# A change to a kernel

A Trainium2 kernel in raw Bass. Each change is traced through the code before it is run; then its result is given, and at the end why.

## The inputs

The reference program's inputs, by name, type and shape:

~~~text
x: float32 [32, 64, 1024]
itok_B_0_15: int32 [32]
itok_B_6_15: int32 [32]
L0_cond_W: float32 [1024, 1024]
L0_cond_lora_A: float32 [16, 1024, 16]
L0_cond_lora_B: float32 [16, 16, 1024]
L0_attn_A_log: float32 [1024, 16]
L0_attn_D: float32 [1024]
L0_attn_x_proj_w: float32 [64, 1024]
L0_attn_dt_proj_w: float32 [1024, 32]
L0_attn_dt_proj_b: float32 [1024]
L0_cond2_base_weight: float32 [1024, 1024]
L0_cond2_base_bias: float32 [1024]
L0_cond2_lora_A_w: float32 [32, 16, 1024]
L0_cond2_lora_B_w: float32 [32, 1024, 16]
L0_ffn_router_w: float32 [4, 1024]
L0_ffn_A: float32 [4, 16, 1024]
L0_ffn_B: float32 [4, 1024, 16]
~~~

## The kernel

This version passes the check below. Parts that the changes do not touch are left out, as marked.

~~~python
import concourse.bass as bass
from concourse import mybir
from contextlib import ExitStack
P = 128
BATCHES, STEPS, D = 32, 64, 1024
R = 16
GROUPS = 8
GB_ = BATCHES // GROUPS
T = GB_ * STEPS
TT = T // P
K = D // P
DTR = 32
E = 4
EM = E * R
HS = R // 2
UNIT = HS * P
UNITS = 4
QT = 32
NQ = T // QT
LAG = 3
NDA, NH, NHC, NDT = 2, 2, 4, 4
LORA2_SCALE = 16.0 / 16.0 ** 0.5
JOBS = {(j, u): [] for j in range(K) for u in range(UNITS)}
# ... lines 24 to 49 left out
LATE = {("dtz", i) for i in range(K + 2) if i != K} | {("Bst", 0)}
BANK, LAST_JOB = {}, {}
# ... lines 52 to 58 left out
OF_PREVIOUS = {"mid", "h2T", "mid2", "gate", "gm", "out"}
OF_NEXT = {"xT", "xr", "cond", "xproj", "Bst"}
def layer_kernel(nc, x, ids1, ids2, W, loraA, loraB, A_log, Dw, xproj_w, dtproj_w, dtproj_b,
                 W2, bias2, lora2A, lora2B, router_w, expA, expB, out):
    fp32, fr, i32 = mybir.dt.float32, mybir.dt.float32r, mybir.dt.int32
    ALU, ACT, AX = mybir.AluOpType, mybir.ActivationFunctionType, mybir.AxisListType
    DynSlice = bass.DynSlice
    ctx = ExitStack()
    with ctx:
        def sb(name, shape, dt=fp32):
            return ctx.enter_context(nc.sbuf_tensor(name, shape, dt))
        def sem(name):
            return ctx.enter_context(nc.semaphore(name))
# ... lines 72 to 74 left out
        own_rank = sb("own_rank", [P, TT, GB_ * R])
        use_hi = sb("use_hi", [P, 1])
        use_lo = sb("use_lo", [P, 1])
        before = sb("before", [P, E, E])
        idx = sb("idx", [1, 2, BATCHES], i32)
        Wsb = sb("Wsb", [P, K, D])
        negA = sb("negA", [P, K, R])
        Dsb = sb("Dsb", [P, K])
        xprojT = sb("xprojT", [P, K, 2 * DTR])
        dtprojT = sb("dtprojT", [DTR + 1, D])
        FT = sb("FT", [P, K, EM + E])
        G2 = sb("G2", [P, K, EM + E + GB_ * R])
        cF = sb("cF", [P, EM + E])
        bias_sb = sb("bias_sb", [P, K])
        expBT = sb("expBT", [EM, D])
        xin = sb("xin", [P, 4, TT, 2 * P])
        xT = sb("xT", [P, K, T])
        GA = sb("GA", [P, K, GB_ * R])
        GBA2 = sb("GBA2", [P, D])
        B2g = sb("B2g", [P, K, GB_ * R])
        FB = sb("FB", [P, EM + E])
        low = sb("low", [P, T])
        u = sb("u", [P, K, T])
        dtin = sb("dtin", [DTR + 1, T])
        BC = sb("BC", [2 * DTR, T])
        Bhl = sb("Bhl", [P, 2, NQ * R], fr)
        Bst = sb("Bst", [P, NQ * R], fr)
        Bd = sb("Bd", [P, NQ, R, QT], fr)
        Cb = sb("Cb", [P, UNITS, UNIT])
        x1 = sb("x1", [P, TT, D])
        x1T = sb("x1T", [P, K, T])
        h2m = sb("h2m", [P, TT, GB_ * R])
        mids = sb("mids", [P, TT, EM + E])
# ... lines 108 to 116 left out
        Du = sb("Du", [P, 4, T])
        parts = sb("parts", [P, 2, T], fr)
        stack = sb("stack", [P, 2, P // QT, TT, P], fr)
        dA = sb("dA", [P, NDA, GB_ * HS * STEPS])
        h = sb("h", [P, NH, UNIT])
        hC = sb("hC", [P, NHC, UNIT])
        xres = sb("xres", [P, 2, TT, P])
        W2c = [x1T[:, 0:4, :].rearrange("p k t -> p (k t)"), x1T[:, 4:8, :].rearrange("p k t -> p (k t)"),
               x1[:, 0, :], x1[:, 1, :]]
        G_n = h[0:EM + E, 1, :]
        hCf = hC[:, :, :].rearrange("p a c -> p (a c)")
        xproj_n = hCf[0:2 * DTR, 0:D]
        F_n = hCf[0:EM + E, D:2 * D]
        expB_n = hCf[:, 2 * D:2 * D + K * EM].rearrange("p (k m) -> p k m", k=K)
        dtproj_n = hCf[:, 2 * D + K * EM:2 * D + K * EM + K * DTR].rearrange("p (k m) -> p k m", k=K)
        dBx = [ctx.enter_context(nc.psum_tensor(f"dBx{i}", [P, UNIT], fp32)) for i in range(2)]
        yp = [ctx.enter_context(nc.psum_tensor(f"yp{i}", [P, 512], fp32)) for i in range(2)]
        jb = [ctx.enter_context(nc.psum_tensor(f"jb{i}", [P, 512], fp32)) for i in range(2)]
        parts_scratch = nc.dram_tensor("parts_scratch", [2, 2, QT, P // QT, T], fp32, kind="Internal").ap()
        c_scratch = nc.dram_tensor("c_scratch", [GROUPS, UNITS, UNIT], fp32, kind="Internal").ap()
        s_idx, s_W0, s_W1, s_par, s_setw, s_F = map(sem, ["idx_in", "W0_in", "W1_in", "params_in", "proj_in", "F_in"])
        s_W2 = [sem(f"W2c{i}_in") for i in range(4)]
        xin_in = [sem(f"xin{i}_in") for i in range(4)]
        ga_in, gb_in, a2_in, b2_in = map(sem, ["ga_in", "gb_in", "a2_in", "b2_in"])
        stack_in = [sem("stack0_in"), sem("stack1_in")]
        xres_in = [sem("xres0_in"), sem("xres1_in")]
        parts_out = sem("parts_out")
        cscr_out = sem("c_scratch_out")
        C_in = [sem(f"C{i}_in") for i in range(UNITS)]
        out_done = [sem("out0_done"), sem("out1_done")]
        s_cst, s_cstv, s_neg = map(sem, ["consts_made", "consts_made_dve", "negA_made"])
        set_full, set_taken, gt_full, gt_taken = map(sem, ["setup_full", "setup_taken", "gt_full", "gt_taken"])
        full, taken = {}, {}
        for _n in ["dtz", "x1T", "dtxT", "xT", "xr", "cond", "mid", "h2T", "gm", "out", "xproj", "Bst", "A2T", "FB"]:
            full[_n], taken[_n] = sem(_n + "_full"), sem(_n + "_taken")
        per_group = {"dtz": K, "x1T": K, "dtxT": K, "xT": 4, "cond": K, "out": 4, "A2T": 2}
        h2_raw, h2_masked, gated = sem("h2_raw"), sem("h2_masked"), sem("gated")
        sp_step, dtx_made, Du_made, hi_made = map(sem, ["softplus_step", "dtx_made", "Du_made", "hi_made"])
        bc_made, b_step, Bd_made = map(sem, ["bc_made", "b_step", "Bd_made"])
        gate_step, gate_exp = sem("gate_step"), sem("gate_exp")
        dA_made, dBx_full, h_made, hC_made, sum_done, x1_made = map(
            sem, ["dA_made", "dBx_full", "h_made", "hC_made", "sum_done", "x1_made"])
        pe_passed, sp_passed = sem("pe_passed"), sem("sp_passed")
        block = ctx.enter_context(nc.Block())
        def wait(eng, s, value):
            if not isinstance(value, int) or value > 0:
                eng.wait_ge(s, value)
        def wait_alone(eng, passed, *waits):
            for s, v in zip(waits[::2], waits[1::2]):
                wait(eng, s, v)
                eng.sem_inc(passed, 1)
        def nth(name, G, i):
            return per_group.get(name, 1) * G + i + 1
        def group_of(name, G):
            return G - 1 if name in OF_PREVIOUS else G + 1 if name in OF_NEXT else G
        def jobs_of(G, j, un):
            first, last = isinstance(G, int) and G == 0, isinstance(G, int) and G == GROUPS - 1
            for name, i in JOBS[j, un]:
                if first and (name in OF_PREVIOUS or (name == "x1T" and i < 0)):
                    continue
                if last and (name in OF_NEXT or (name in ("dtz", "dtxT") and i >= K)):
                    continue
                yield name, i, group_of(name, G)
        def groups(eng, body):
            body(0)
            with eng.Fori(1, GROUPS - 1) as G:
                body(G)
            body(GROUPS - 1)
        x_tok = x.rearrange("b s d -> (b s) d").rearrange("(g tt p) d -> g p tt d", tt=TT, p=P)
        out_tok = out.rearrange("b s d -> (b s) d").rearrange("(g tt p) d -> g p tt d", tt=TT, p=P)
        def of_group(ap, G):
            return ap[G] if isinstance(G, int) else ap[DynSlice(G, 1)].rearrange("o p tt d -> (o p) tt d")
        def load_x(eng, G, i):
            wait(eng, taken["xT"], 4 * (G - 1) + i + 1)
            eng.dma_start(xin[:, i, :, :], of_group(x_tok, G)[:, :, 2 * P * i:2 * P * (i + 1)]).then_inc(xin_in[i], 16)
        @block.sync
        def _(sp_e):
            def load_adapters(G, which, table, dst, s):
                for b in range(GB_):
                    v = sp_e.value_load(idx[0:1, which, DynSlice(G * GB_ + b, 1)], min_val=0, max_val=table.shape[0] - 1)
                    sp_e.dma_start(dst(b), table[DynSlice(v, 1)].rearrange(
                        "o (k p) r -> p (o k) r" if table.shape[1] == D else "o r d -> (o r) d",
                        **({"p": P} if table.shape[1] == D else {}))).then_inc(s, 16)
            def load_lora_a(G):
                wait_alone(sp_e, sp_passed, full["xr"], G)
                load_adapters(G, 0, loraA, lambda b: GA[:, :, R * b:R * (b + 1)], ga_in)
            def load_lora_b(G):
                wait_alone(sp_e, sp_passed, full["cond"], K * G)
                load_adapters(G, 0, loraB, lambda b: GBA2[R * b:R * (b + 1), :], gb_in)
            def load_lora2(G):
                wait_alone(sp_e, sp_passed, full["A2T"], 2 * G)
                load_adapters(G, 1, lora2A, lambda b: GBA2[64 + R * b:64 + R * (b + 1), :], a2_in)
                wait_alone(sp_e, sp_passed, full["FB"], G)
                load_adapters(G, 1, lora2B, lambda b: B2g[:, :, R * b:R * (b + 1)], b2_in)
            def put_stack(g, i):
                t, par = K * g + i, i % 2
                for hl, made in enumerate([hi_made, taken["dtxT"]]):
                    wait_alone(sp_e, sp_passed, made, t + 1, stack_in[par], 32 * (K // 2 * g + i // 2))
                    sp_e.dma_start(parts_scratch[par, hl].rearrange("p a t -> a p t"),
                                   parts[:, hl, :].bitcast(fp32)).then_inc(parts_out, 16)
                wait_alone(sp_e, sp_passed, parts_out, 32 * (t + 1), dBx_full, UNITS * (t - 1))
                for hl in range(2):
                    sp_e.dma_start(
                        stack[64 * hl:64 * (hl + 1), par, :, :, :].bitcast(fp32).rearrange("p a tt d -> p (a tt d)"),
                        parts_scratch[par, hl].rearrange("p a t -> p (a t)").unsqueeze(0).to_broadcast([2, QT, P // QT * T]))\
                        .then_inc(stack_in[par], 16)
            def load_xres(G, j, t):
                wait(sp_e, x1_made, t - 1)
                sp_e.dma_start(xres[:, j % 2, :, :], of_group(x_tok, G)[:, :, P * j:P * (j + 1)])\
                    .then_inc(xres_in[j % 2], 16)
            def put_c(G):
                wait(sp_e, bc_made, 3 * G + 3)
                dst = c_scratch[G] if isinstance(G, int) else c_scratch[DynSlice(G, 1)].rearrange("o a c -> (o a) c")
                for hh in range(2):
                    for p in range(2):
                        sp_e.dma_start(
                            dst[2 * hh + p].rearrange("(b n t) -> n b t", b=2, n=HS),
                            BC[48 + HS * hh:48 + HS * (hh + 1), p * P:(p + 1) * P].rearrange("n (b t) -> n b t", b=2))\
                            .then_inc(cscr_out, 16)
            def spread_c(G, un):
                if un == 0:
                    wait(sp_e, cscr_out, 64 * G + 64)
                wait(sp_e, hC_made, UNITS * K * G - UNITS + un + 1)
                src = c_scratch[G] if isinstance(G, int) else c_scratch[DynSlice(G, 1)].rearrange("o a c -> (o a) c")
                sp_e.dma_start(Cb[:, un, :], src[un:un + 1, :].to_broadcast([P, UNIT])).then_inc(C_in[un], 16)
            def store(G, i):
                wait_alone(sp_e, sp_passed, taken["out"], 4 * G + i + 1)
                tt, half = i // 2, i % 2
                sp_e.dma_start(of_group(out_tok, G)[:, tt, half * 512:(half + 1) * 512], obuf[:, i % 2, :])\
                    .then_inc(out_done[i % 2], 16)
            sp_e.dma_start(idx[0:1, 0, :], ids1.rearrange("(o n) -> o n", o=1)).then_inc(s_idx, 16)
            sp_e.dma_start(idx[0:1, 1, :], ids2.rearrange("(o n) -> o n", o=1)).then_inc(s_idx, 16)
            for i in range(4):
                load_x(sp_e, 0, i)
            sp_e.dma_start(xproj_n, xproj_w).then_inc(s_setw, 16)
            sp_e.dma_start(dtproj_n, dtproj_w.rearrange("(k p) r -> p k r", p=P)).then_inc(s_setw, 16)
            sp_e.dma_start(negA[:, :, :], A_log.rearrange("(k p) n -> p k n", p=P)).then_inc(s_par, 16)
            sp_e.dma_start(dtprojT[DTR:DTR + 1, :], dtproj_b.rearrange("(o n) -> o n", o=1)).then_inc(s_par, 16)
            for dst, src in ((Dsb, Dw), (bias_sb, bias2)):
                sp_e.dma_start(dst[:, :], src.rearrange("(k p) -> p k", p=P),
                               allow_slow_non_contiguous=True).then_inc(s_par, 16)
            sp_e.dma_start(F_n[0:EM, :], expA.rearrange("e r d -> (e r) d")).then_inc(s_F, 16)
            sp_e.dma_start(F_n[EM:EM + E, :], router_w).then_inc(s_F, 16)
            for e in range(E):
                sp_e.dma_start(expB_n[:, :, R * e:R * (e + 1)], expB[e].rearrange("(k p) r -> p k r", p=P))\
                    .then_inc(s_F, 16)
            for half in range(2):
                sp_e.dma_start(Wsb[:, :, half * 512:(half + 1) * 512],
                               W.rearrange("(k p) o -> p k o", p=P)[:, :, half * 512:(half + 1) * 512]).then_inc((s_W0, s_W1)[half], 16)
                if half == 0:
                    sp_e.wait_ge(s_idx, 32)
                    load_lora_a(0)
                    load_lora_b(0)
            for k in range(K):
                wait(sp_e, gt_full, k - 3)
                sp_e.dma_start(W2c[k % 4], W2[P * k:P * (k + 1), :]).then_inc(s_W2[k % 4], 16)
                if k == 3:
                    put_c(0)
            put_stack(0, 0)
            for un in range(UNITS):
                spread_c(0, un)
            def body(G):
                last = isinstance(G, int) and G == GROUPS - 1
                first = isinstance(G, int) and G == 0
                for j in range(K):
                    t = K * G + j
                    for un in range(UNITS):
                        if un == 0:
                            if j:
                                load_xres(G, j - 1, t - 1)
                            elif not first:
                                load_xres(G - 1, K - 1, t - 1)
                        if (j, un) == (0, 0) and not last:
# ... lines 290 to 314 left out
        def _(pool):
            made = 0
            def step(ins):
                nonlocal made
                made += 1
                ins.then_inc(s_cst, 1)
                pool.wait_ge(s_cst, made)
            def select(view, pattern, base, cm, op=ALU.not_equal, fill=1.0):
                step(pool.affine_select(out=view, in_=view, compare_op=op, fill=fill, base=base,
                                        pattern=pattern, channel_multiplier=cm))
            step(pool.memset(ident[:, :], 0.0))
            select(ident[:, :], [[-1, P]], 0, 1)
            step(pool.memset(own_batch[:, :], 1.0))
            v = own_batch[:, :].rearrange("p (b t) -> p b t", b=GB_)
            select(v, [[-R, GB_], [0, STEPS]], 0, 1, ALU.is_ge, 0.0)
            select(v, [[R, GB_], [0, STEPS]], R - 1, -1, ALU.is_ge, 0.0)
            step(pool.memset(own_rank[:, :, :], 0.0))
            for b in range(GB_):
                step(pool.memset(own_rank[STEPS * (b % 2):STEPS * (b % 2 + 1), b // 2, R * b:R * (b + 1)], 1.0))
            step(pool.memset(diag32[:, :], 0.0))
            for q in range(4):
                select(diag32[QT * q:QT * (q + 1), :], [[-1, QT]], 0, 1)
            step(pool.memset(before[:, :, :], 1.0))
            select(before[:, :, :], [[1, E], [-1, E]], 0, 0, ALU.is_gt, 0.0)
            for q in range(4):
                step(pool.memset(use_hi[QT * q:QT * (q + 1), :], float(q % 2 == 0)))
                step(pool.memset(use_lo[QT * q:QT * (q + 1), :], float(q % 2 == 1)))
            step(pool.memset(dtin[DTR:DTR + 1, :], 1.0))
            def make_dtx(t, i):
                pool.wait_ge(taken["dtz"], t + 1)
                wait(pool, full["dtxT"], t)
                pool.tensor_tensor(dtx[:, :], dt[:, i % NDT, :], u[:, i % K, :], ALU.mult).then_inc(dtx_made, 1)
            pool.wait_ge(taken["cond"], K)
            make_dtx(0, 0)
            make_dtx(1, 1)
            def body(G):
                for j in range(K):
                    for un in range(UNITS):
                        s = UNITS * (K * G + j) + un
                        pool.wait_ge(h_made, s + 1)
                        wait(pool, sum_done, s - NHC + 1)
                        if j == 0:
                            pool.wait_ge(C_in[un], 16 * G + 16)
                        pool.tensor_tensor(
                            hC[:, un % NHC, :].rearrange("p (n b t) -> p b n t", n=HS, b=2),
                            h[:, un % NH, :].rearrange("p (b n t) -> p b n t", n=HS, b=2),
                            Cb[:, un, :].rearrange("p (b n t) -> p b n t", n=HS, b=2), ALU.mult).then_inc(hC_made, 1)
                        for name, i, g in jobs_of(G, j, un - 1) if un else ():
                            if name == "dtz" and i != K:
                                make_dtx(K * g + i, i)
                        for name, i, g in jobs_of(G, j, un):
                            if (name, i) == ("dtz", K):
                                pool.wait_ge(taken["cond"], K * (g + 2))
                                make_dtx(K * g + i, i)
            groups(pool, body)
        @block.scalar
        def _(act):
            def softplus_parts(t, i, bank):
                act.wait_ge(full["dtz"], t + 1)
                wait(act, taken["dtz"], t)
                b = sp[:, :]
                act.activation(b, jb[bank][:, 0:T], ACT.Abs).then_inc(sp_step, 1)
                act.wait_ge(sp_step, 3 * t + 1)
                act.activation(b, b, ACT.Exp, scale=-1.0).then_inc(sp_step, 1)
                act.wait_ge(sp_step, 3 * t + 2)
                act.activation(b, b, ACT.Ln, bias=1.0).then_inc(sp_step, 1)
                wait(act, sum_done, UNITS * (t - 3))
                act.activation(Du[:, i % 4, :], u[:, i % K, :], ACT.Copy, scale=Dsb[:, i % K:i % K + 1]).then_inc(Du_made, 1)
            def decays(G, j, half, part):
                q = 2 * (K * G + j) + half
                if part == 0:
                    act.wait_ge(taken["dtz"], K * G + j + 1)
                    wait(act, h_made, 2 * (q - NDA) + 2)
                for n in range(4 * part, 4 * part + 4):
                    act.activation(
                        dA[:, half % NDA, :].rearrange("p (b n t) -> p b n t", b=GB_, n=HS)[:, :, n, 1:STEPS],
                        dt[:, j % NDT, :].rearrange("p (b t) -> p b t", b=GB_)[:, :, 1:STEPS],
                        ACT.Exp, scale=negA[:, j, HS * half + n:HS * half + n + 1]).then_inc(dA_made, 1)
            def job(name, i, g, bank):
                psum = jb[bank]
                if name == "dtz":
                    return softplus_parts(K * g + i, i, bank)
                if name in ("xr", "mid", "gate", "out"):
                    return
                if name == "mid2":
                    act.wait_ge(gate_step, GATE_STEPS * g + 2)
                    act.activation(gate[:, 1, :], gate[:, 0, :], ACT.Exp).then_inc(gate_exp, 1)
                    return
                act.wait_ge(full[name], nth(name, g, i))
                if name == "dtxT":
                    t = K * g + i
                    wait(act, parts_out, 32 * t)
                    act.activation(parts[:, 0, :], psum[:, 0:T], ACT.Copy).then_inc(hi_made, 1)
                elif name == "x1T":
                    act.activation(x1T[:, i % K, :], psum[:, 0:T], ACT.Copy).then_inc(taken[name], 1)
                elif name == "xT":
                    act.activation(xT[:, 2 * i:2 * i + 2, :].rearrange("p k t -> p (k t)"), psum[:, :], ACT.Copy)\
                        .then_inc(taken[name], 1)
                elif name == "cond":
                    wait(act, dtx_made, K * (g - 1) + i + 1)
                    wait(act, Du_made, K * (g - 1) + i + 1)
                    act.activation(u[:, i, :], psum[:, 0:T], ACT.Copy).then_inc(taken[name], 1)
                elif name == "xproj":
                    wait(act, cscr_out, 64 * g)
                    for s in out_done:
                        wait(act, s, 32 * (g - 1))
                    act.activation(dtin[0:DTR, :], psum[0:DTR, 0:T], ACT.Copy).then_inc(bc_made, 1)
                    act.activation(BC[DTR:2 * DTR, :], psum[DTR:2 * DTR, 0:T], ACT.Copy).then_inc(bc_made, 1)
                    act.activation(
                        B4[DTR:2 * DTR, :].rearrange("p (q a t) -> p q a t", q=NQ, a=4),
                        psum[DTR:2 * DTR, 0:T].rearrange("p (q t) -> p q t", q=NQ).unsqueeze(2)
                        .to_broadcast([DTR, NQ, 4, QT]), ACT.Copy).then_inc(bc_made, 1)
                elif name == "Bst":
                    act.activation(Bhl[:, 0, :], psum[:, 0:NQ * R], ACT.Copy).then_inc(b_step, 1)
                elif name == "A2T":
                    act.activation(G2[:, 4 * i:4 * i + 4, EM + E:], psum[:, 0:256].rearrange("p (k m) -> p k m", k=4),
                                   ACT.Copy).then_inc(taken[name], 1)
                elif name == "FB":
                    act.activation(FB[64:P, :], psum[64:P, 0:EM + E], ACT.Copy).then_inc(taken[name], 1)
                elif name == "h2T":
                    act.activation(low[64:P, :], psum[0:64, 0:T], ACT.Copy).then_inc(taken[name], 1)
                elif name == "gm":
                    act.activation(gm[:, :], psum[0:EM, 0:T], ACT.Copy).then_inc(taken[name], 1)
            act.add_instruction(mybir.InstLoadActFuncSet(name=nc.get_next_instruction_name(), act_func_set_id=LN_EXP_TABLES))
            act.wait_ge(s_par, 64)
            act.activation(negA[:, :, :], negA[:, :, :], ACT.Exp).then_inc(s_neg, 1)
            act.wait_ge(s_neg, 1)
            act.mul(negA[:, :, :], negA[:, :, :], -1.0).then_inc(s_neg, 1)
            act.wait_ge(s_neg, 2)
            act.wait_ge(s_cstv, 1)
            act.wait_ge(set_full, 1)
            act.activation(xprojT[:, :, :].rearrange("p k m -> p (k m)"), jb[0][:, :], ACT.Copy).then_inc(set_taken, 1)
            for i in range(2):
                act.wait_ge(set_full, 2 + i)
                act.activation(dtprojT[0:DTR, 512 * i:512 * (i + 1)], jb[1 - i][0:DTR, :], ACT.Copy).then_inc(set_taken, 1)
            for i in range(4):
                job("xT", i, 0, (i + 1) % 2)
            for i in range(2):
                act.wait_ge(set_full, 4 + i)
                act.activation(FT[:, 4 * i:4 * i + 4, :].rearrange("p k m -> p (k m)"), jb[1 - i][:, 0:4 * (EM + E)], ACT.Copy)\
                    .then_inc(set_taken, 1)
            for i in range(2):
                act.wait_ge(set_full, 6 + i)
                act.activation(expBT[:, 512 * i:512 * (i + 1)], jb[1 - i][0:EM, :], ACT.Copy).then_inc(set_taken, 1)
            for o in range(K):
                job("cond", o, 0, o % 2)
            job("xproj", 0, 0, 0)
            job("dtz", 0, 0, 1)
            job("Bst", 0, 0, 0)
# ... lines 464 to 468 left out
            for i in range(2):
                act.activation(G_n[:, 512 * i:512 * (i + 1)], yp[i][0:EM + E, :], ACT.Copy).then_inc(gt_taken, 1)
            for i in range(2):
                act.wait_ge(set_full, 8 + i)
                act.activation(G2[:, 4 * i:4 * i + 4, 0:EM + E], jb[i][:, 0:4 * (EM + E)].rearrange("p (k m) -> p k m", k=4),
                               ACT.Copy).then_inc(set_taken, 1)
            act.wait_ge(set_full, 10)
            act.activation(cF[:, :], jb[0][:, 0:EM + E], ACT.Copy).then_inc(set_taken, 1)
            def body(G):
                last = isinstance(G, int) and G == GROUPS - 1
# ... lines 479 to 497 left out
        def _(dve):
            def step_size(t, i, bank):
                dve.wait_ge(sp_step, 3 * t + 3)
                wait(dve, dA_made, R * (t - NDT + 1))
                dve.scalar_tensor_tensor(dt[:, i % NDT, :], jb[bank][:, 0:T], 0.0, sp[:, :], ALU.max, ALU.add)\
                    .then_inc(taken["dtz"], 1)
            def add_residual(G, j, t):
                dve.wait_ge(sum_done, UNITS * (t + 1))
                dve.wait_ge(xres_in[j % 2], 16 * (K // 2 * G + j // 2 + 1))
                if j == 0:
                    wait(dve, taken["out"], 4 * G)
                dve.tensor_tensor(x1[:, :, P * j:P * (j + 1)], yp[j % 2][:, 0:T].rearrange("p (tt d) -> p tt d", tt=TT),
                                  xres[:, j % 2, :, :], ALU.add).then_inc(x1_made, 1)
            def b_diagonals(G, un):
                dve.wait_ge(b_step, 4 * G + 4)
                half, p = un // 2, un % 2
                of = [P, NQ // 2, HS, QT]
                dve.tensor_tensor(
                    Bd[:, NQ // 2 * p:NQ // 2 * (p + 1), HS * half:HS * (half + 1), :],
                    Bst[:, :].bitcast(fp32).rearrange("p (q n) -> p q n", q=NQ)
                    [:, NQ // 2 * p:NQ // 2 * (p + 1), HS * half:HS * (half + 1)].unsqueeze(3).to_broadcast(of),
                    diag32[:, :].unsqueeze(1).unsqueeze(1).to_broadcast(of), ALU.mult).then_inc(Bd_made, 1)
            def te(i):
                return gate[:, i, :].rearrange("p (a e) -> p a e", a=TT)
            def ee(i):
                return beats[:, i, :].rearrange("p (a e f) -> p (a e) f", e=E, f=E)
            def gating(g, second):
                n = 6 if second else 0
                def link(ins):
                    nonlocal n
                    n += 1
                    ins.then_inc(gate_step, 1)
                    dve.wait_ge(gate_step, GATE_STEPS * g + n)
# ... lines 531 to 563 left out
            def job(name, i, g, bank):
                if name == "gate":
                    return gating(g, True)
                psum = jb[bank]
                if name == "dtz":
                    return step_size(K * g + i, i, bank)
                if name == "dtxT":
                    t = K * g + i
                    dve.wait_ge(hi_made, t + 1)
                    dve.tensor_tensor(parts[:, 1, :], psum[:, 0:T], parts[:, 0, :].bitcast(fp32), ALU.subtract)\
                        .then_inc(taken[name], 1)
                elif name == "xr":
                    dve.wait_ge(full[name], g + 1)
                    dve.tensor_tensor(low[0:64, :], psum[0:64, 0:T], own_batch[0:64, :], ALU.mult).then_inc(taken[name], 1)
                elif name == "Bst":
                    dve.wait_ge(b_step, 4 * g + 1)
                    dve.tensor_tensor(Bhl[:, 1, :], psum[:, 0:NQ * R], Bhl[:, 0, :].bitcast(fp32), ALU.subtract)\
                        .then_inc(b_step, 1)
                    dve.wait_ge(b_step, 4 * g + 2)
                    dve.tensor_scalar(Bst[:, :], Bhl[:, 0, :].bitcast(fp32), use_hi[:, :], None, ALU.mult).then_inc(b_step, 1)
                    dve.wait_ge(b_step, 4 * g + 3)
                    dve.scalar_tensor_tensor(Bst[:, :], Bhl[:, 1, :].bitcast(fp32), use_lo[:, :], Bst[:, :].bitcast(fp32),
                                             ALU.mult, ALU.add).then_inc(b_step, 1)
                elif name == "mid":
                    dve.wait_ge(h2_raw, g + 1)
                    dve.tensor_tensor(h2m[:, :, :], psum[:, 0:TT * G2W].rearrange("p (a c) -> p a c", a=TT)[:, :, EM + E:],
                                      own_rank[:, :, :], ALU.mult).then_inc(h2_masked, 1)
                elif name == "mid2":
                    dve.wait_ge(full["mid"], g + 1)
                    dve.tensor_tensor(mids[:, :, :], psum[:, 0:TT * G2W].rearrange("p (a c) -> p a c", a=TT)[:, :, 0:EM + E],
                                      cF[:, :].unsqueeze(1).to_broadcast([P, TT, EM + E]), ALU.add).then_inc(taken["mid"], 1)
                    dve.wait_ge(taken["mid"], g + 1)
                    gating(g, False)
                elif name == "out":
                    dve.wait_ge(full[name], 4 * g + i + 1)
                    if i >= 2:
                        wait(dve, out_done[i % 2], 16 * (2 * g + 1))
                    tt, half = i // 2, i % 2
                    dve.tensor_tensor(obuf[:, i % 2, :], psum[:, :], x1[:, tt, half * 512:(half + 1) * 512], ALU.add)\
                        .then_inc(taken[name], 1)
            for i in range(NDA):
                last = dve.memset(dA[:, i, :].rearrange("p (b n t) -> p (b n) t", b=GB_, n=HS)[:, :, 0:1], 0.0)
            last.then_inc(s_cstv, 1)
            dve.wait_ge(s_cst, CONSTS)
            job("xr", 0, 0, 1)
            job("dtz", 0, 0, 1)
            job("Bst", 0, 0, 0)
            for un in range(UNITS):
                b_diagonals(0, un)
            job("dtz", 1, 0, 1)
            job("dtxT", 0, 0, 0)
            def body(G):
                first, final = (isinstance(G, int) and G == g for g in (0, GROUPS - 1))
                for j in range(K):
                    t = K * G + j
                    for un in range(UNITS):
# ... lines 620 to 627 left out
                        dve.wait_ge(dA_made, R * t + HS * (half + 1))
                        wait(dve, hC_made, s - NH + 1)
                        dve.tensor_tensor_scan(h[:, un % NH, :], dA[:, half % NDA, UNIT * p:UNIT * (p + 1)], dBx[un % 2][:, :],
                                               0.0, ALU.mult, ALU.add).then_inc(h_made, 1)
                        if j == K - 1 and not final:
                            b_diagonals(G + 1, un)
                        for name, i, g in jobs_of(G, j, un - 1) if un else ():
                            if (name, i) in LATE:
                                job(name, i, g, BANK[name, i])
# ... lines 637 to 647 left out
        def _(pe):
            tenant = {}
            def mm(o, lhsT, rhs, start, stop, **kw):
                return pe.matmul(o, lhsT, rhs, start=start, stop=stop, **kw)
            def tr(o, in_, n, first=0):
                return pe.matmul(o, in_, ident[first:first + n, first:first + n], is_transpose=True, start=True, stop=True)
            def job(name, i, g, bank):
                operand = {"Bst": (bc_made, 3 * g + 3), "A2T": (a2_in, 64 * g + 64),
                           "h2T": (h2_masked, g + 1), "gm": (gated, g + 1)}.get(name, ())
                if name == "gate":
                    return
                if name == "mid2":
                    psum = jb[bank]
                    pe.wait_ge(taken["h2T"], g + 1)
                    pe.wait_ge(taken["FB"], g + 1)
                    for tt in range(TT):
                        last = mm(psum[:, G2W * tt:G2W * tt + EM + E], low[64:P, P * tt:P * (tt + 1)], FB[64:P, :],
                                  False, True, skip_group_check=True)
                    last.then_inc(full["mid"], 1)
                    return
                if operand:
                    wait_alone(pe, pe_passed, *tenant.get(bank, ()), *operand)
                elif bank in tenant:
                    wait(pe, *tenant[bank])
                tenant[bank] = (taken[name], nth(name, g, i))
                psum = jb[bank]
                if name == "dtz":
                    pe.wait_ge(bc_made, 3 * (g if i < K else g + 1) + 1)
                    last = mm(psum[:, 0:T], dtprojT[:, P * (i % K):P * (i % K + 1)], dtin[:, :], True, True)
                elif name == "dtxT":
                    pe.wait_ge(dtx_made, K * g + i + 1)
                    for tt in range(TT):
                        last = tr(psum[:, P * tt:P * (tt + 1)], dtx[:, P * tt:P * (tt + 1)], P)
                elif name == "x1T":
                    pe.wait_ge(x1_made, K * g + i + 1)
                    for tt in range(TT):
                        last = tr(psum[:, P * tt:P * (tt + 1)], x1[:, tt, P * (i % K):P * (i % K + 1)], P)
                elif name == "xT":
                    pe.wait_ge(xin_in[i], 16 * (g + 1))
                    for a in range(2):
                        for tt in range(TT):
                            c = (a * TT + tt) * P
                            last = tr(psum[:, c:c + P], xin[:, i, tt, P * a:P * (a + 1)], P)
                elif name == "xr":
                    pe.wait_ge(taken["xT"], 4 * g + 4)
                    pe.wait_ge(ga_in, 64 * g + 64)
                    for k in range(K):
                        last = mm(psum[0:64, 0:T], GA[:, k, :], xT[:, k, :], k == 0, k == K - 1)
                elif name == "cond":
                    for k in range(K):
                        mm(psum[:, 0:T], Wsb[:, k, P * i:P * (i + 1)], xT[:, k, :], k == 0, False)
                    if i == 0:
                        pe.wait_ge(taken["xr"], g + 1)
                        pe.wait_ge(gb_in, 64 * g + 64)
                    last = mm(psum[:, 0:T], GBA2[0:64, P * i:P * (i + 1)], low[0:64, :], False, True)
                elif name == "xproj":
                    pe.wait_ge(taken["cond"], K * g + K)
                    for k in range(K):
                        last = mm(psum[0:2 * DTR, 0:T], xprojT[:, k, :], u[:, k, :], k == 0, k == K - 1)
                    tenant[bank] = (bc_made, 3 * g + 3)
                elif name == "Bst":
                    for q in range(NQ):
                        last = pe.matmul(psum[:, R * q:R * (q + 1)], B4[DTR:DTR + R, P * q:P * (q + 1)],
                                         ident[DTR:DTR + R, DTR:DTR + R], is_transpose=True, start=True, stop=True)
                    tenant[bank] = (b_step, 4 * g + 2)
                elif name == "A2T":
                    for a in range(4):
                        k = 4 * i + a
                        last = tr(psum[:, 64 * a:64 * (a + 1)], GBA2[64:P, P * k:P * (k + 1)], 64, 64)
                elif name == "FB":
                    pe.wait_ge(b2_in, 64 * g + 64)
                    for k in range(K):
                        last = mm(psum[64:P, 0:EM + E], B2g[:, k, :], FT[:, k, :], k == 0, k == K - 1)
                elif name == "mid":
                    pe.wait_ge(taken["x1T"], K * g + K)
                    pe.wait_ge(taken["A2T"], 2 * g + 2)
# ... lines 724 to 728 left out
                    return
                elif name == "h2T":
                    for tt in range(TT):
                        last = tr(psum[0:64, P * tt:P * (tt + 1)], h2m[:, tt, :], P)
                elif name == "gm":
                    for tt in range(TT):
                        last = tr(psum[0:EM, P * tt:P * (tt + 1)], gmT[:, tt, :], P)
# ... lines 736 to 740 left out
            def b_times_dtx(G, j, un):
# ... lines 742 to 745 left out
                if j == 0:
                    pe.wait_ge(Bd_made, UNITS * G + un + 1)
                wait(pe, h_made, s - 1)
                for b in range(2):
                    for a in range(2):
# ... lines 751 to 756 left out
            def sum_states(G, j, un):
# ... lines 758 to 760 left out
                if un == 0:
                    wait(pe, x1_made, t - 1)
                y = yp[j % 2][:, P * p:P * (p + 1)]
                for n in range(HS):
# ... lines 765 to 771 left out
                last.then_inc(sum_done, 1)
            def set_up(bank, n):
                wait(pe, set_taken, n)
            pe.wait_ge(s_cst, CONSTS)
            pe.wait_ge(s_setw, 32)
# ... lines 777 to 779 left out
            for i in range(2):
                set_up(1 - i, i)
                for a in range(4):
                    last = tr(jb[1 - i][0:DTR, P * a:P * (a + 1)], dtproj_n[:, 4 * i + a, :], P)
                last.then_inc(set_full, 1)
            tenant[1], tenant[0] = (set_taken, 2), (set_taken, 3)
            for i in range(4):
                job("xT", i, 0, (i + 1) % 2)
            pe.wait_ge(s_F, 96)
            n = EM + E
            for i in range(2):
                wait(pe, taken["xT"], 3 + i)
                for a in range(4):
                    last = tr(jb[1 - i][:, n * a:n * (a + 1)], F_n[:, P * (4 * i + a):P * (4 * i + a + 1)], n)
                last.then_inc(set_full, 1)
            for i in range(2):
                set_up(1 - i, 4 + i)
                for a in range(4):
                    last = tr(jb[1 - i][0:EM, P * a:P * (a + 1)], expB_n[:, 4 * i + a, :], P)
                last.then_inc(set_full, 1)
            tenant[1], tenant[0] = (set_taken, 6), (set_taken, 7)
            job("xr", 0, 0, 1)
            pe.wait_ge(s_W0, 16)
            for o in range(K):
                if o == 4:
                    pe.wait_ge(s_W1, 16)
                job("cond", o, 0, o % 2)
            pe.wait_ge(s_par, 64)
            job("xproj", 0, 0, 0)
            def times_W2(k):
                pe.wait_ge(s_W2[k % 4], 16 * (k // 4 + 1))
                for c in range(2):
                    last = mm(yp[c][0:n, :], FT[:, k, :], W2c[k % 4][:, 512 * c:512 * (c + 1)], k == 0, k == K - 1)
                last.then_inc(gt_full, 1)
            times_W2(0)
            job("dtz", 0, 0, 1)
            times_W2(1)
            job("Bst", 0, 0, 0)
# ... lines 818 to 824 left out
            for i in range(2):
                for a in range(4):
                    last = tr(jb[i][:, n * a:n * (a + 1)], G_n[:, P * (4 * i + a):P * (4 * i + a + 1)], n)
                last.then_inc(set_full, 1)
            wait(pe, set_taken, 8)
            for k in range(K):
                last = mm(jb[0][:, 0:n], bias_sb[:, k:k + 1].to_broadcast([P, P]), FT[:, k, :], k == 0, k == K - 1)
            last.then_inc(set_full, 1)
            pe.wait_ge(set_taken, 10)
            def body(G):
                first = isinstance(G, int) and G == 0
# ... lines 836 to 850 left out
            G = GROUPS - 1
# ... lines 852 to 861 left out
LN_EXP_TABLES = 6
GATE_STEPS = 10
DECAYS_FIRST = (1, 2, 3)
G2W = EM + E + GB_ * R
CONSTS = 26
_INS = ['x', 'itok_B_0_15', 'itok_B_6_15', 'L0_cond_W', 'L0_cond_lora_A', 'L0_cond_lora_B', 'L0_attn_A_log', 'L0_attn_D',
        'L0_attn_x_proj_w', 'L0_attn_dt_proj_w', 'L0_attn_dt_proj_b', 'L0_cond2_base_weight', 'L0_cond2_base_bias',
        'L0_cond2_lora_A_w', 'L0_cond2_lora_B_w', 'L0_ffn_router_w', 'L0_ffn_A', 'L0_ffn_B']
def kernel(**inputs):
# ... lines 871 to 876 left out
    for name in _INS:
        a = _np.ascontiguousarray(inputs[name])
        arrays[f"in_{name}"] = a
        args.append(nc.dram_tensor(f"in_{name}", a.shape, _mybir.dt.from_np(a.dtype), kind="ExternalInput").ap())
    o = nc.dram_tensor("out_0", (BATCHES, STEPS, D), _mybir.dt.float32, kind="ExternalOutput").ap()
# ... lines 882 to 885 left out
~~~

## The check

Each version is built for the chip and then run in the instruction-level simulator with its race detector on. The run must end, and the outputs must be finite and agree with the reference within bounds. A version can fail by a data race, a semaphore race, a deadlock, NaN or inf, wrong values, a read of memory that it has not written, or a refusal by the build. The simulator fills memory that was never written with NaN and refuses most reads of bytes that still belong to an earlier tile. The race detector takes semaphore waits and drains, with what follows from them, as order. Queue order serves between TensorE's matmuls and transposes, except in the row-tile case below; on another engine it does not order a compute instruction's write after an earlier compute instruction's read, whatever the distance. It also counts as data races, when nothing orders them, two engines on one PSUM bank and 32-partition quadrant, reads included; two matmuls from different row tiles of one tiling mode into one bank and quadrant; and two Pool instructions in which different Q7 cores both read or both write the same 16 partitions, the cores being counted from each operand's start partition. A wait on an engine's compute instruction covers its earlier compute instructions. Most reads of SBUF or PSUM bytes last written under another tensor's name are refused, padding included.

## Change 1, to the kernel above

~~~diff
--- before.py
+++ after.py
@@ -81,7 +81,7 @@
         negA = sb("negA", [P, K, R])
         Dsb = sb("Dsb", [P, K])
         xprojT = sb("xprojT", [P, K, 2 * DTR])
-        dtprojT = sb("dtprojT", [DTR + 1, D])
+        dtprojT = sb("dtprojT", [3 * DTR + 2, D], fr)
         FT = sb("FT", [P, K, EM + E])
         G2 = sb("G2", [P, K, EM + E + GB_ * R])
         cF = sb("cF", [P, EM + E])
@@ -95,7 +95,7 @@
         FB = sb("FB", [P, EM + E])
         low = sb("low", [P, T])
         u = sb("u", [P, K, T])
-        dtin = sb("dtin", [DTR + 1, T])
+        dtin = sb("dtin", [3 * DTR + 2, T], fr)
         BC = sb("BC", [2 * DTR, T])
         Bhl = sb("Bhl", [P, 2, NQ * R], fr)
         Bst = sb("Bst", [P, NQ * R], fr)
@@ -123,6 +123,8 @@
         xres = sb("xres", [P, 2, TT, P])
         W2c = [x1T[:, 0:4, :].rearrange("p k t -> p (k t)"), x1T[:, 4:8, :].rearrange("p k t -> p (k t)"),
                x1[:, 0, :], x1[:, 1, :]]
+        b_raw = h[0:1, 0, :]
+        b_part = [stack[0:1, i, :, :, :].rearrange("p a tt d -> p (a tt d)") for i in range(2)]
         G_n = h[0:EM + E, 1, :]
         hCf = hC[:, :, :].rearrange("p a c -> p (a c)")
         xproj_n = hCf[0:2 * DTR, 0:D]
@@ -141,6 +143,7 @@
         stack_in = [sem("stack0_in"), sem("stack1_in")]
         xres_in = [sem("xres0_in"), sem("xres1_in")]
         parts_out = sem("parts_out")
+        s_bias, b_split, w_hi, dtin_hi, dtin_lo = map(sem, ["bias_in", "bias_split", "w_hi", "dtin_hi", "dtin_lo"])
         cscr_out = sem("c_scratch_out")
         C_in = [sem(f"C{i}_in") for i in range(UNITS)]
         out_done = [sem("out0_done"), sem("out1_done")]
@@ -251,7 +254,7 @@
             sp_e.dma_start(xproj_n, xproj_w).then_inc(s_setw, 16)
             sp_e.dma_start(dtproj_n, dtproj_w.rearrange("(k p) r -> p k r", p=P)).then_inc(s_setw, 16)
             sp_e.dma_start(negA[:, :, :], A_log.rearrange("(k p) n -> p k n", p=P)).then_inc(s_par, 16)
-            sp_e.dma_start(dtprojT[DTR:DTR + 1, :], dtproj_b.rearrange("(o n) -> o n", o=1)).then_inc(s_par, 16)
+            sp_e.dma_start(b_raw, dtproj_b.rearrange("(o n) -> o n", o=1)).then_inc(s_par, 16)
             for dst, src in ((Dsb, Dw), (bias_sb, bias2)):
                 sp_e.dma_start(dst[:, :], src.rearrange("(k p) -> p k", p=P),
                                allow_slow_non_contiguous=True).then_inc(s_par, 16)
@@ -267,6 +270,9 @@
                     sp_e.wait_ge(s_idx, 32)
                     load_lora_a(0)
                     load_lora_b(0)
+            sp_e.wait_ge(b_split, 2)
+            for i in range(2):
+                sp_e.dma_start(dtprojT[3 * DTR + i:3 * DTR + i + 1, :].bitcast(fp32), b_part[i].bitcast(fp32)).then_inc(s_bias, 16)
             for k in range(K):
                 wait(sp_e, gt_full, k - 3)
                 sp_e.dma_start(W2c[k % 4], W2[P * k:P * (k + 1), :]).then_inc(s_W2[k % 4], 16)
@@ -339,7 +345,7 @@
             for q in range(4):
                 step(pool.memset(use_hi[QT * q:QT * (q + 1), :], float(q % 2 == 0)))
                 step(pool.memset(use_lo[QT * q:QT * (q + 1), :], float(q % 2 == 1)))
-            step(pool.memset(dtin[DTR:DTR + 1, :], 1.0))
+            step(pool.memset(dtin[3 * DTR:, :].bitcast(fp32), 1.0))
             def make_dtx(t, i):
                 pool.wait_ge(taken["dtz"], t + 1)
                 wait(pool, full["dtxT"], t)
@@ -418,7 +424,8 @@
                     wait(act, cscr_out, 64 * g)
                     for s in out_done:
                         wait(act, s, 32 * (g - 1))
-                    act.activation(dtin[0:DTR, :], psum[0:DTR, 0:T], ACT.Copy).then_inc(bc_made, 1)
+                    act.activation(dtin[0:DTR, :], psum[0:DTR, 0:T], ACT.Copy).then_inc(dtin_hi, 1)
+                    act.activation(dtin[DTR:2 * DTR, :], psum[0:DTR, 0:T], ACT.Copy).then_inc(bc_made, 1)
                     act.activation(BC[DTR:2 * DTR, :], psum[DTR:2 * DTR, 0:T], ACT.Copy).then_inc(bc_made, 1)
                     act.activation(
                         B4[DTR:2 * DTR, :].rearrange("p (q a t) -> p q a t", q=NQ, a=4),
@@ -437,6 +444,7 @@
                     act.activation(gm[:, :], psum[0:EM, 0:T], ACT.Copy).then_inc(taken[name], 1)
             act.add_instruction(mybir.InstLoadActFuncSet(name=nc.get_next_instruction_name(), act_func_set_id=LN_EXP_TABLES))
             act.wait_ge(s_par, 64)
+            act.activation(b_part[0], b_raw, ACT.Copy).then_inc(b_split, 1)
             act.activation(negA[:, :, :], negA[:, :, :], ACT.Exp).then_inc(s_neg, 1)
             act.wait_ge(s_neg, 1)
             act.mul(negA[:, :, :], negA[:, :, :], -1.0).then_inc(s_neg, 1)
@@ -446,7 +454,8 @@
             act.activation(xprojT[:, :, :].rearrange("p k m -> p (k m)"), jb[0][:, :], ACT.Copy).then_inc(set_taken, 1)
             for i in range(2):
                 act.wait_ge(set_full, 2 + i)
-                act.activation(dtprojT[0:DTR, 512 * i:512 * (i + 1)], jb[1 - i][0:DTR, :], ACT.Copy).then_inc(set_taken, 1)
+                for row in (0, 2 * DTR):
+                    act.activation(dtprojT[row:row + DTR, 512 * i:512 * (i + 1)], jb[1 - i][0:DTR, :], ACT.Copy).then_inc(w_hi, 1)
             for i in range(4):
                 job("xT", i, 0, (i + 1) % 2)
             for i in range(2):
@@ -575,6 +584,10 @@
                 elif name == "xr":
                     dve.wait_ge(full[name], g + 1)
                     dve.tensor_tensor(low[0:64, :], psum[0:64, 0:T], own_batch[0:64, :], ALU.mult).then_inc(taken[name], 1)
+                elif name == "xproj":
+                    dve.wait_ge(dtin_hi, g + 1)
+                    dve.tensor_tensor(dtin[2 * DTR:3 * DTR, :], psum[0:DTR, 0:T], dtin[0:DTR, :].bitcast(fp32), ALU.subtract)\
+                        .then_inc(dtin_lo, 1)
                 elif name == "Bst":
                     dve.wait_ge(b_step, 4 * g + 1)
                     dve.tensor_tensor(Bhl[:, 1, :], psum[:, 0:NQ * R], Bhl[:, 0, :].bitcast(fp32), ALU.subtract)\
@@ -605,7 +618,15 @@
                 last = dve.memset(dA[:, i, :].rearrange("p (b n t) -> p (b n) t", b=GB_, n=HS)[:, :, 0:1], 0.0)
             last.then_inc(s_cstv, 1)
             dve.wait_ge(s_cst, CONSTS)
+            dve.wait_ge(b_split, 1)
+            dve.tensor_tensor(b_part[1], b_raw, b_part[0].bitcast(fp32), ALU.subtract).then_inc(b_split, 1)
+            for i in range(2):
+                c = slice(512 * i, 512 * (i + 1))
+                dve.wait_ge(w_hi, 2 * i + 2)
+                dve.tensor_tensor(dtprojT[DTR:2 * DTR, c], jb[1 - i][0:DTR, :], dtprojT[0:DTR, c].bitcast(fp32), ALU.subtract)\
+                    .then_inc(set_taken, 1)
             job("xr", 0, 0, 1)
+            job("xproj", 0, 0, 0)
             job("dtz", 0, 0, 1)
             job("Bst", 0, 0, 0)
             for un in range(UNITS):
@@ -668,11 +689,13 @@
                 if operand:
                     wait_alone(pe, pe_passed, *tenant.get(bank, ()), *operand)
                 elif bank in tenant:
-                    wait(pe, *tenant[bank])
+                    for s, v in zip(tenant[bank][::2], tenant[bank][1::2]):
+                        wait(pe, s, v)
                 tenant[bank] = (taken[name], nth(name, g, i))
                 psum = jb[bank]
                 if name == "dtz":
                     pe.wait_ge(bc_made, 3 * (g if i < K else g + 1) + 1)
+                    pe.wait_ge(dtin_lo, (g if i < K else g + 1) + 1)
                     last = mm(psum[:, 0:T], dtprojT[:, P * (i % K):P * (i % K + 1)], dtin[:, :], True, True)
                 elif name == "dtxT":
                     pe.wait_ge(dtx_made, K * g + i + 1)
@@ -704,7 +727,7 @@
                     pe.wait_ge(taken["cond"], K * g + K)
                     for k in range(K):
                         last = mm(psum[0:2 * DTR, 0:T], xprojT[:, k, :], u[:, k, :], k == 0, k == K - 1)
-                    tenant[bank] = (bc_made, 3 * g + 3)
+                    tenant[bank] = (bc_made, 3 * g + 3, dtin_lo, g + 1)
                 elif name == "Bst":
                     for q in range(NQ):
                         last = pe.matmul(psum[:, R * q:R * (q + 1)], B4[DTR:DTR + R, P * q:P * (q + 1)],
@@ -805,6 +828,7 @@
                     pe.wait_ge(s_W1, 16)
                 job("cond", o, 0, o % 2)
             pe.wait_ge(s_par, 64)
+            pe.wait_ge(s_bias, 32)
             job("xproj", 0, 0, 0)
             def times_W2(k):
                 pe.wait_ge(s_W2[k % 4], 16 * (k // 4 + 1))
~~~

### Trace

1. Hunks in order.
- `dtprojT` becomes [98, 1024] float32r; `dtin` becomes [98, 256] float32r.
- New views: `b_raw` = `h[0:1, 0, :]`; `b_part[i]` = partition 0 of `stack` slot i, 4·2·128 = 1024 elements.
- New semaphores `s_bias`, `b_split`, `w_hi`, `dtin_hi`, `dtin_lo`.
- The bias DMA lands in `b_raw`, still on `s_par`.
- Sync waits `b_split` ≥ 2, then two DMAs write `dtprojT` rows 96, 97 on `s_bias`.
- Pool sets `dtin[96:98]` to 1.0 through an fp32 view.
- ScalarE "xproj": the first copy increments `dtin_hi`; a new copy into `dtin[32:64]` increments `bc_made`.
- ScalarE copies `b_raw` to `b_part[0]`, increments `b_split`.
- ScalarE setup writes `dtprojT` rows 0:32 and 64:96, increments `w_hi` in place of `set_taken`.
- VectorE gains an "xproj" job: reads `psum[0:32, 0:T]`, writes `dtin[64:96]`, increments `dtin_lo`.
- VectorE prologue: `b_part[1]`, `dtprojT[32:64]` with `set_taken`, and `job("xproj", 0, 0, 0)`.
- TensorE: tenant waits come in pairs; "dtz" waits `dtin_lo`; the "xproj" tenant adds `dtin_lo`; a wait on `s_bias` ≥ 32.

2. Shapes and space. Both grown tensors keep their bytes per partition: 4096 and 1024; only the partition count grows, to 98 of 128. The "dtz" matmul contracts 98 rows, both operands float32r from partition 0, output 128 × 256 fp32 in one bank. Row pairing: hi·hi (0:32), weight lo·`dtin` hi (32:64), weight hi·`dtin` lo (64:96), bias hi and lo against ones (96, 97). The pairing sums to the original product less the lo·lo term.

3. Operand legality. `dtin[96:98]` starts at partition 96, a quadrant start, and it replaces one `step`, so `CONSTS = 26` holds. The VectorE subtracts each take one PSUM input and one SBUF input, both from partition 0; the bias subtract takes two SBUF inputs, both at partition 0, so the same quadrant. Outputs start at 0, 32 or 64. The two new DMAs use fp32 views on both sides, so no cast is asked of the Sync queue. Whether an fp32-view memset or DMA may feed a float32r matmul operand, the Trainium skill does not say; a refusal here stays an open, minor risk.

4. Bias chain. `s_par` still gets four DMAs (negA, bias, `Dsb`, `bias_sb`) = 64. `act.wait_ge(s_par, 64)` precedes the read of `b_raw`. `b_split` goes 1 (ScalarE), then VectorE waits 1, increments to 2, then Sync waits 2: each increment is chained behind the last. Is `h` slot 0 overwritten early? The first scan into `h[:, 0, :]` waits on `dA_made`, which follows `taken["dtz"]`, a later VectorE instruction than the subtract, and ScalarE's read is covered by `b_split` ≥ 1. `G_n` uses slot 1. Is `stack` overwritten early? `put_stack(0, 0)` waits `hi_made` ≥ 1, behind TensorE's "dtxT", behind `pe.wait_ge(s_bias, 32)`; both DMAs have finished reading `b_part` by then. The views keep the names `h` and `stack`.

5. Can Sync's new wait deadlock? VectorE's subtract needs `s_cst` ≥ 26 (Pool alone) and `b_split` ≥ 1 (needs `s_par`, issued earlier on Sync). `load_lora_a(0)` and `load_lora_b(0)` wait for value 0, skipped. Nothing depends on later Sync work, so the wait is met.

6. `set_taken` by hand. ScalarE gives 1 after `xprojT`. TensorE i=0: `set_up(1, 0)` no wait, writes `jb[1]`; i=1: waits 1, writes `jb[0]`. ScalarE copies: `w_hi` 1, 2 from `jb[1]`, 3, 4 from `jb[0]`. VectorE waits `w_hi` ≥ 2, reads `jb[1]`, gives 2; waits 4, reads `jb[0]`, gives 3. Could VectorE's increment come first and meet the wait for 1? It follows `w_hi` 2, a later ScalarE instruction than the `xprojT` copy, so that wait covers it. During VectorE's read of `jb[1]`, ScalarE reads `jb[0]`: another bank. ScalarE returns to `jb[1]` only after `full["xT"]` ≥ 1, behind `tenant[1] = (set_taken, 2)`; `jb[0]` sits behind (`set_taken`, 3). Increment 4 comes after `set_full` 4, after both. Totals remain 10. No conflict in this block.

7. "xproj", group 0, bank `jb[0]`. TensorE writes `psum[0:64, 0:256]` and `full["xproj"]` reaches 1 (the closing increment is in lines left out). ScalarE then issues four reads with no wait between them:
- a: `psum[0:DTR]` into `dtin[0:32]`, `dtin_hi` = 1;
- b: `act.activation(dtin[DTR:2 * DTR, :], psum[0:DTR, 0:T], ACT.Copy).then_inc(bc_made, 1)`, partitions 0–31;
- c, d: `psum[32:64]`, quadrant 1.
VectorE: `dve.wait_ge(dtin_hi, g + 1)`, then reads `psum[0:DTR, 0:T]`, partitions 0–31 of `jb[0]`.

8. Is VectorE's read ordered with b? `dtin_hi` is attached to a; a wait covers that instruction and earlier ones, and b is later. VectorE's earlier waits (`w_hi`, `full["xr"]`, `s_cst`, `b_split`) all name events before TensorE's "xproj" matmuls. In the other direction, b waits on nothing from VectorE: `cscr_out` 0 and `out_done` −32 are skipped, and `dtin_lo` is waited on only by TensorE. So b and the subtract both read bank `jb[0]`, quadrant 0, from two engines with no order. The Trainium skill, "PSUM — Partial Sum Buffer", states that a ScalarE read with a VectorE read on one bank and quadrant raises a collision, and the check counts it. All deciding lines of group 0 are printed. In step 6 the wait `2 * i + 2` covers both copies; here the wait covers only the first. Reads c and d are in quadrant 1 and are clear. This is a data race in the prologue.

9. Remaining counts. `bc_made` is still 3 per group (b, c, d). "dtz" waits 3g+1 (b, covering a) and `dtin_lo` g+1: g=0 needs 1; g=3, i<8 needs 4; g=6, i=8 needs 8, given by "xproj" of group 7. "Bst" on bank 0 passes the four-entry tenant to `wait_alone`, which takes pairs: (`bc_made`, 3), (`dtin_lo`, 1). Whether VectorE's loop body dispatches "xproj" for groups 1–7 is in lines left out, as is the order of later `dtin` rewrites against earlier "dtz" reads.

10. Weighing. The bank-and-quadrant conflict of step 8 lacks order on every schedule and arises at group 0, before the loop, so it ranks above anything in the unseen bodies. A build refusal over the float32r producers of step 3 would come earlier but rests on no stated rule. The forecast is a data race on `jb[0]` partitions 0–31 between ScalarE's second `dtin` copy and VectorE's subtract.

Verdict before the run: it fails with a data race (chance of passing: 4 in 100).

### Result

The version failed with a data race.

~~~text
PsumBankConflict: PSUM bank conflict (core 0): DVE READ(jb0) and the earlier Activation READ(jb0) both use PSUM bank 6, partitions 0-31, and nothing orders them: the earlier instruction is Activation instruction #26 and engine DVE is only synchronized with Activation instructions through #25.
Prior Instruction I-2169 : ACT Activation out=[dt.float32r@dtin_set+8192:[[256, 32], [1, 256]]] in=[dt.float32@jb0_set:[[512, 32], [1, 256]], 0, 1, 0] func=ActivationFunctionType.Copy  update:S[bc_made]++1
Current Instruction I-3454 : DVE TensorTensor wait:S[dtin_hi]>=1 out=[dt.float32r@dtin_set+16384:[[256, 32], [1, 256]]] in=[dt.float32@jb0_set:[[512, 32], [1, 256]], dt.float32@dtin_set:[[256, 32], [1, 256]]] op=AluOpType.subtract  update:S[dtin_lo]++1
~~~

## Trying a fix

Step 8 found this: Activation #26 is the `bc_made` copy, and `dtin_hi` takes DVE only through #25, so both read `jb0`, bank 6, partitions 0-31. One repair is to order the subtract after #26; swapping the two copies' increments does so without another semaphore.

~~~diff
--- before.py
+++ after.py
@@ -425,6 +425,6 @@
                     for s in out_done:
                         wait(act, s, 32 * (g - 1))
-                    act.activation(dtin[0:DTR, :], psum[0:DTR, 0:T], ACT.Copy).then_inc(dtin_hi, 1)
-                    act.activation(dtin[DTR:2 * DTR, :], psum[0:DTR, 0:T], ACT.Copy).then_inc(bc_made, 1)
+                    act.activation(dtin[0:DTR, :], psum[0:DTR, 0:T], ACT.Copy).then_inc(bc_made, 1)
+                    act.activation(dtin[DTR:2 * DTR, :], psum[0:DTR, 0:T], ACT.Copy).then_inc(dtin_hi, 1)
                     act.activation(BC[DTR:2 * DTR, :], psum[DTR:2 * DTR, 0:T], ACT.Copy).then_inc(bc_made, 1)
                     act.activation(
~~~

`dtin_hi` now covers both quadrant 0 reads before the subtract. `bc_made` still counts three per group, and its third increment still covers all four copies for the bank's next tenant. "dtz" reaches the second copy through `dtin_lo`, which follows `dtin_hi`. The remaining risk is a second fault in the loop: whether VectorE dispatches "xproj" there, and in what order, rests on left-out lines. Dispatch is likely, so a pass is likely. Chance of passing: 79 in 100.

The patched version passed the check.

The run confirms that covering both quadrant-0 copies is enough for the check; the patched version was not run on a chip. The patch cures the fault and keeps the change whole. The overlap that it takes away, of the second copy with VectorE's subtract, is the fault itself. In the failing version, a wait in that VectorE job on `bc_made` ≥ 3g + 1 would have served too. The forecast's word on loop dispatch guessed at left-out lines.

## Why change 1 failed

The deciding rule is the check's: two engines on one PSUM bank and 32-partition quadrant need an order, reads included. The Trainium skill, "PSUM — Partial Sum Buffer", agrees: a ScalarE read overlapping a VectorE read of the same bank and quadrant raises `PSUM_COLLISION` and can return wrong data, so on a chip the subtract or the copy could read wrong data whenever the two overlap (not run). Before the change these lines were safe because VectorE had no "xproj" job.

The trace in hindsight. Step 8 decided it, and the run bore it out. The result settles the doubt of step 3 for this toolchain: the build accepted the fp32-view memset and DMAs that feed the float32r matmul operands, since the run reached the simulator; behaviour on a chip is not run. Step 7 rested on left-out lines for the `full["xproj"]` increment. Step 9 left open the loop's dispatch of VectorE's "xproj" and the later `dtin` rewrites; the patched version, whose patch changes ScalarE's "xproj" job but no dispatch, passed in the simulator with values within bounds. The trace named no second fault, and the patched run showed none.

To carry over. When a change adds a second engine's access, read or write, to a PSUM bank and 32-partition quadrant, list every access of the first engine there and check that each is ordered before or after the new one. For those that come before, the awaited increment, or one that it follows from through a chain of waits, must sit on the last of them or on a later compute instruction of that engine, or on or behind a later drain of that engine; those that come after must wait for the new access, directly or through other engines' waits.
